# A change to a kernel

A Trainium2 kernel in Tile for eight cores. Each change is traced through the code before it is run; then its result is given, and at the end why.

## The inputs

From the reference program:

~~~python
kernel_name = 'mk_macaron_d1_jaxref_r8_8e3625'
~~~

The reference program's inputs, by name, type and shape, before any split over the cores:

~~~text
L0_attn_hidden_states: bfloat16 [8, 256, 128]
L0_attn_Wq: bfloat16 [128, 128]
L0_attn_Wk: bfloat16 [128, 128]
L0_attn_Wv: bfloat16 [128, 128]
L0_attn_Wg: bfloat16 [128, 128]
L0_attn_Wo: bfloat16 [128, 128]
L0_attn_lepe_w: bfloat16 [128, 1, 5]
L0_attn_lepe_b: bfloat16 [128]
L0_ffn_Wr: bfloat16 [128, 8]
L0_ffn_br: bfloat16 [8]
L0_ffn_W1: bfloat16 [8, 128, 512]
L0_ffn_b1: bfloat16 [8, 512]
L0_ffn_W2: bfloat16 [8, 512, 128]
L0_ffn_b2: bfloat16 [8, 128]
~~~

## The kernel

This version passes the check below.

~~~python
import numpy as np
import concourse.bass as bass
import concourse.tile as tile
from concourse import mybir
BF = mybir.dt.bfloat16
F32 = mybir.dt.float32
U32 = mybir.dt.uint32
ALU = mybir.AluOpType
ACTF = mybir.ActivationFunctionType
AX = mybir.AxisListType
ET = mybir.EngineType
P = 128
S = 256
E = 8
EPS = 1e-5
def input_shard_spec():
    return {"L0_attn_hidden_states": (("core_a", "core_b", "hbm"), None, None)}
def _tables():
    import ml_dtypes
    ident = np.eye(P, dtype=np.float32)
    rt = np.zeros((P, P), np.float32)
    for h in range(8):
        for j in range(8):
            rt[h * 16 + 8 + j, h * 16 + j] = -1.0
            rt[h * 16 + j, h * 16 + 8 + j] = 1.0
    inv = 1.0 / 10000.0 ** (np.arange(0, 16, 2, dtype=np.float32) / 16)
    fr = np.arange(S, dtype=np.float32)[:, None] * inv[None, :]
    emb = np.concatenate([fr, fr], axis=-1)
    cos, sin = np.cos(emb), np.sin(emb)
    cosT = np.tile(cos.T, (8, 1)) * 0.25
    sinT = np.tile(sin.T, (8, 1)) * 0.25
    tk = np.stack([cos, sin], axis=1).reshape(2, P, 32).transpose(1, 0, 2)
    tf = np.stack([cos[:, :8], sin[:, :8]], axis=1).reshape(2, P, 16).transpose(1, 0, 2)
    head = np.arange(P) // 16
    mask = (head[:, None] == head[None, :]).astype(np.float32)
    mask8 = (head[:, None] == np.arange(8)[None, :]).astype(np.float32)
    sel8 = ((np.arange(P) % 8)[:, None] == (np.arange(16) % 8)[None, :]).astype(np.float32)
    iota8 = np.tile(np.arange(8, dtype=np.float32), (P, 1))
    sub = ident.copy()
    sub[P - 1, :] = -1.0
    sub[P - 1, P - 1] = 0.0
    cb = np.concatenate([sub, ident, rt, tk.reshape(P, 64), mask], axis=1)
    cf = np.concatenate([iota8, ident, tf.reshape(P, 32), mask8, sel8, cosT, sinT], axis=1)
    return np.ascontiguousarray(cb.astype(ml_dtypes.bfloat16)), np.ascontiguousarray(cf.astype(np.float32))
def kernel(tc: tile.TileContext, ins: dict, outs: list) -> None:
    nc = tc.nc
    x_d = ins["L0_attn_hidden_states"]
    out = outs[0]
    cb_np, cf_np = _tables()
    cb_d = nc.inline_tensor(cb_np, name="cb")
    cf_d = nc.inline_tensor(cf_np, name="cf")
    with (
        tc.sbuf_pool(name="w", bufs=1) as wp,
        tc.sbuf_pool(name="a", bufs=1) as ap,
        tc.sbuf_pool(name="h", bufs=8) as hp,
        tc.psum_pool(name="ph", bufs=4) as php,
        tc.psum_pool(name="py", bufs=2) as pyp,
        tc.psum_pool(name="pm", bufs=1) as pmp,
        tc.psum_pool(name="pj", bufs=1) as pjp,
        tc.manual_schedule(engines={ET.PE, ET.DVE, ET.Activation, ET.SP, ET.Pool}),
    ):
        x = ap.tile([P, 2, P], BF, name="x")
        nc.sync.dma_start(out=x[:], in_=x_d[:, :, :].rearrange("o (t p) d -> p (o t) d", t=2))
        zt = wp.tile([P, 512], BF, name="zt")
        nc.vector.memset(zt[:], 0.0)
        b2 = wp.tile([P, P], BF, name="b2")
        nc.vector.memset(b2[:], 0.0)
        cb = wp.tile([P, cb_np.shape[1]], BF, name="cb")
        cf = wp.tile([P, cf_np.shape[1]], F32, name="cf")
        sub = cb[:, 0:128]
        ident = cb[:, 128:256]
        irt = cb[:, 128:384]
        tok_t = cb[:, 384:448]
        mask = cb[:, 448:576]
        iota8 = cf[:, 0:8]
        ident32 = cf[:, 8:136]
        tokf = cf[:, 136:168]
        mask8 = cf[:, 168:176]
        sel16 = cf[:, 176:192]
        trigT = cf[:, 192:704].rearrange("p (a s) -> p a s", a=2)
        W1r = wp.tile([P, E, 512], BF, name="W1r")
        W1b = wp.tile([P, E, 512], BF, name="W1b")
        W1 = wp.tile([P, E, 512], BF, name="W1")
        W2 = wp.tile([P, E, 4, P], BF, name="W2")
        w1_d = ins["L0_ffn_W1"]
        w2_d = ins["L0_ffn_W2"]
        wr_d = ins["L0_ffn_Wr"]
        Wrr = wp.tile([P, E], BF, name="Wrr")
        Wrb = wp.tile([P, E], BF, name="Wrb")
        Wrh = wp.tile([P, E], BF, name="Wrh")
        Wrl = wp.tile([P, E], BF, name="Wrl")
        Wraw = wp.tile([P, 5, P], BF, name="Wraw")
        lw = wp.tile([P, 5], BF, name="lw")
        lb = wp.tile([P, 1], BF, name="lb")
        nc.vector.memset(Wrb[:], 0.0)
        nc.scalar.dma_start(out=cb[:, 0:256], in_=cb_d[:, 0:256])
        nc.gpsimd.dma_start(out=Wrr[0 : P - 1, :], in_=wr_d[0 : P - 1, :])
        nc.gpsimd.dma_start(out=Wrr[P - 1 : P, :], in_=ins["L0_ffn_br"][:].rearrange("(o e) -> o e", o=1))
        nc.gpsimd.dma_start(out=Wrb[0 : P - 1, :], in_=wr_d[P - 1 : P, :].to_broadcast([P - 1, E]))
        nc.gpsimd.dma_start(
            out=W1[P - 1 : P, :, :], in_=ins["L0_ffn_b1"][:, :].rearrange("(o e) h -> o e h", o=1)
        )
        nc.gpsimd.dma_start(out=b2[0:E, :], in_=ins["L0_ffn_b2"][:, :])
        nc.gpsimd.dma_start(out=lw[:], in_=ins["L0_attn_lepe_w"][:, :, :].rearrange("c o k -> c (o k)"))
        nc.gpsimd.dma_start(out=lb[:], in_=ins["L0_attn_lepe_b"][:].rearrange("(c o) -> c o", o=1))
        def ld1(e):
            nc.sync.dma_start(out=W1r[:, e, :], in_=w1_d[e, :, :])
            if e != 3:
                nc.sync.dma_start(out=W1b[:, e, :], in_=w1_d[e, P - 1 : P, :].to_broadcast([P, 512]))
        def ld2(e):
            nc.sync.dma_start(out=W2[:, e, :, :], in_=w2_d[e, :, :].rearrange("(p c) d -> p c d", c=4))
        ld1(0)
        ld1(1)
        ld2(0)
        nc.sync.dma_start(out=cf[:, 0:8], in_=cf_d[:, 0:8])
        ld1(2)
        ld1(3)
        ld2(1)
        ld1(4)
        ld1(5)
        ld2(2)
        ld1(6)
        ld2(3)
        ld1(7)
        for e in range(4, E):
            ld2(e)
        for i, n in enumerate(("Wq", "Wk", "Wv", "Wg", "Wo")):
            nc.sync.dma_start(out=Wraw[:, i, :], in_=ins["L0_attn_" + n][:, :])
        nc.sync.dma_start(out=cb[:, 256:], in_=cb_d[:, 256:])
        nc.sync.dma_start(out=cf[:, 8:192], in_=cf_d[:, 8:192])
        nc.sync.dma_start(out=cf[:, 192:], in_=cf_d[:, 192:])
        ones = wp.tile([P, P], BF, name="ones")
        nc.vector.memset(ones[:], 1.0)
        ctok = wp.tile([P, 8], BF, name="ctok")
        nc.vector.memset(ctok[:], float(S) / P)
        epst = wp.tile([P, 1], F32, name="epst")
        nc.vector.memset(epst[:], EPS)
        xn1 = ap.tile([P, 2, P], BF, name="xn1")
        xn3 = ap.tile([P, 2, P], BF, name="xn3")
        nc.vector.memset(xn1[:, :, P - 1 :], 1.0)
        nc.vector.memset(xn3[:, :, P - 1 :], 1.0)
        aT = ap.tile([P, S + 4], BF, name="aT")
        nc.vector.memset(aT[:, 0:2], 0.0)
        nc.vector.memset(aT[:, 2 + S :], 0.0)
        junk = pjp.tile([P, 512], F32, name="junk")
        def warm(n, w=512):
            for _ in range(n):
                nc.tensor.matmul(junk[:, 0:w], lhsT=zt[:, 0:P], rhs=zt[:, 0:w], start=True, stop=True)
        def sub_w1(e):
            eng = nc.gpsimd if e in (5, 6) else nc.vector
            eng.tensor_tensor(
                out=W1[0 : P - 1, e, :], in0=W1r[0 : P - 1, e, :], in1=W1b[0 : P - 1, e, :], op=ALU.subtract
            )
        class LN:
            def __init__(self, nm, src, dst, width):
                self.src, self.dst, self.w = src, dst, width
                self.st = ap.tile([P, 2, 6], F32, name=nm + "st")
                self.mv = ap.tile([P, 2, 2], F32, name=nm + "mv")
                self.sd = ap.tile([P, 2], F32, name=nm + "sd")
                self.rs = ap.tile([P, 2], F32, name=nm + "rs")
            def stats(self, t):
                nc.vector.bn_stats(self.st[:, t, :], self.src[t])
            def aggr(self, t):
                nc.vector.bn_aggr(self.mv[:, t, :], self.st[:, t, :])
            def sqrt(self, t0, t1):
                nc.scalar.activation(self.sd[:, t0:t1], self.mv[:, t0:t1, 1], ACTF.Sqrt, bias=epst[:])
            def recip(self, t0, t1):
                nc.vector.reciprocal(self.rs[:, t0:t1], self.sd[:, t0:t1])
            def norm(self, t):
                nc.vector.tensor_scalar(
                    self.dst[:, t, 0 : self.w], self.src[t][:, 0 : self.w],
                    self.mv[:, t, 0:1], self.rs[:, t : t + 1], op0=ALU.subtract, op1=ALU.mult,
                )
        class Router:
            def __init__(self, nm, xT):
                self.xT = xT
                mk = lambda s, n, d=F32: ap.tile(s, d, name=nm + n)
                self.mx = mk([P, 2, E], "mx")
                self.ix = mk([P, 2, E], "ix", U32)
                self.th = mk([P, 2, E], "th")
                self.om = mk([P, 2, E + 1], "om")
                nc.vector.memset(self.om[:, :, E:], -2.0 * E)
                self.eq = mk([P, 2, E], "eq")
                self.sm = mk([P, 2], "sm")
                self.ixf = mk([P, 2], "ixf")
                self.gate = mk([P, 2, E], "gate")
                self.gb = mk([P, 2, P], "gb", BF)
                self.gT = mk([P, 2, P], "gT", BF)
                nc.vector.memset(self.gb[:], 0.0)
            def logits(self, ts):
                self.pl = (pmp if ts[0] == 0 else pjp).tile([P, 2, E], F32, name="pm" if ts[0] == 0 else "junk")
                for t in ts:
                    sl = self.xT[:, t * P : (t + 1) * P]
                    nc.tensor.matmul(self.pl[:, t, :], lhsT=sl, rhs=Wrh[:], start=True, stop=False)
                    nc.tensor.matmul(self.pl[:, t, :], lhsT=sl, rhs=Wrl[:], start=False, stop=True)
            def steps(self, ts, joint):
                r = slice(ts[0], ts[-1] + 1)
                n = len(ts)
                om, th, pl, sm, eq = self.om, self.th, self.pl, self.sm, self.eq
                bc = lambda v: v.rearrange("p (t o) -> p t o", o=1).to_broadcast([P, n, E])
                def top():
                    for t in ts:
                        nc.vector.max(self.mx[:, t, :], pl[:, t, :])
                    if joint:
                        for t in ts:
                            nc.vector.max_index(self.ix[:, t, :], self.mx[:, t, :], pl[:, t, :])
                        nc.vector.tensor_tensor(out=th[:, r, :], in0=pl[:, r, :], in1=bc(self.mx[:, r, 0]), op=ALU.subtract)
                def index():
                    if not joint:
                        for t in ts:
                            nc.vector.max_index(self.ix[:, t, :], self.mx[:, t, :], pl[:, t, :])
                def tanh():
                    if joint:
                        nc.scalar.activation(th[:, r, :], th[:, r, :], ACTF.Tanh, scale=-1.0)
                    else:
                        for t in ts:
                            nc.scalar.activation(
                                th[:, t, :], pl[:, t, :], ACTF.Tanh, bias=self.mx[:, t, 0:1], scale=-1.0
                            )
                def ixf():
                    nc.vector.tensor_copy(self.ixf[:, r], self.ix[:, r, 0])
                def equal():
                    nc.vector.tensor_tensor(
                        out=eq[:, r, :], in0=iota8.rearrange("p (o e) -> p o e", o=1).to_broadcast([P, n, E]),
                        in1=bc(self.ixf[:, r]), op=ALU.is_equal,
                    )
                def gates():
                    for dst in (self.gate[:, r, :], self.gb[:, r, 0:E]):
                        nc.vector.tensor_tensor(out=dst, in0=eq[:, r, :], in1=bc(sm[:, r]), op=ALU.mult)
                return [
                    top,
                    tanh,
                    index,
                    ixf,
                    equal,
                    lambda: nc.vector.tensor_scalar(om[:, r, 0:E], th[:, r, :], 0.25, 0.25, op0=ALU.mult, op1=ALU.add),
                    lambda: nc.vector.reciprocal(om[:, r, 0:E], om[:, r, 0:E]),
                    lambda: nc.vector.tensor_reduce(sm[:, r], om[:, r, :], axis=AX.X, op=ALU.add),
                    lambda: nc.vector.reciprocal(sm[:, r], sm[:, r]),
                    gates,
                ]
            def gT_pe(self, ts):
                self.pg = pmp.tile([P, 2, P], BF, name="pm")
                for t in ts:
                    nc.tensor.transpose(self.pg[:, t, :], self.gb[:, t, :], ident)
            def gT_ev(self, ts, copy=nc.vector.tensor_copy):
                a, b = ts[0], ts[-1] + 1
                copy(self.gT[:, a:b, :], self.pg[:, a:b, :])
            def b2_pe(self, ts):
                self.pbb = pmp.tile([P, 2, P], F32, name="pm")
                for t in ts:
                    nc.tensor.matmul(self.pbb[:, t, :], lhsT=self.gT[:, t, :], rhs=b2[:], start=True, stop=True)
            def b2_add(self, acc, ts):
                a, b = ts[0], ts[-1] + 1
                nc.vector.tensor_tensor(out=acc[:, a:b, :], in0=self.pbb[:, a:b, :], in1=acc[:, a:b, :], op=ALU.add)
        xT1 = ap.tile([P, S], BF, name="xT1")
        xT3 = ap.tile([P, S], BF, name="xT3")
        r1 = Router("r1", xT1)
        r3 = Router("r3", xT3)
        x1 = ap.tile([P, 2, P], F32, name="x1")
        ln1 = LN("l1", [x[:, 0, :], x[:, 1, :]], xn1, P - 1)
        warm(8)
        ln1.stats(0)
        ln1.stats(1)
        ln1.aggr(0)
        ln1.sqrt(0, 1)
        ln1.aggr(1)
        ln1.sqrt(1, 2)
        ln1.recip(0, 1)
        ln1.recip(1, 2)
        ln1.norm(0)
        ln1.norm(1)
        sub_w1(0)
        pt = pmp.tile([P, 2, P], BF, name="pm")
        for t in range(2):
            nc.tensor.transpose(pt[:, t, :], xn1[:, t, :], ident)
        warm(1, 256)
        wr32 = wp.tile([P, E], F32, name="wr32")
        nc.vector.tensor_tensor(out=wr32[:], in0=Wrr[:], in1=Wrb[:], op=ALU.subtract)
        for t in range(2):
            nc.vector.tensor_copy(xT1[:, t * P : (t + 1) * P], pt[:, t, :])
        nc.vector.tensor_scalar(Wrh[:], wr32[:], 0.5, None, op0=ALU.mult)
        sub_w1(1)
        nc.vector.scalar_tensor_tensor(Wrl[:], wr32[:], 0.5, Wrh[:], op0=ALU.mult, op1=ALU.subtract)
        hs = {}
        def up1(e):
            h = hp.tile([P, 4, S], BF, name="h1")
            for hf in range(2):
                ph = php.tile([P, 2, S], F32, name="ph")
                for c in range(2):
                    nc.tensor.matmul(
                        ph[:, c, :], lhsT=W1[:, e, 2 * hf + c :: 4], rhs=xT1[:], start=True, stop=True
                    )
                nc.scalar.activation(h[:, 2 * hf : 2 * hf + 2, :], ph[:], ACTF.Gelu)
            hs[e] = h
        def down1(e):
            h = hs.pop(e)
            py = (pmp if e == 2 else pyp).tile([P, 2, P], F32, name="pm" if e == 2 else "py")
            pz = pmp.tile([P, 2, P], F32, name="pm") if e == E - 1 else py
            for t in range(2):
                for c in range(4):
                    nc.tensor.matmul(
                        (py, pz)[t][:, t, :], lhsT=h[:, c, t * P : (t + 1) * P], rhs=W2[:, e, c, :],
                        start=(c == 0), stop=(c == 3),
                    )
            return py, pz
        def comb1(e, py, ts=(0, 1)):
            for t in ts:
                nc.vector.scalar_tensor_tensor(
                    x1[:, t, :], py[t][:, t, :], r1.gate[:, t, e : e + 1], (x if e == 0 else x1)[:, t, :],
                    op0=ALU.mult, op1=ALU.add,
                )
        diag = wp.tile([P, 5, P], BF, name="diag")
        W4 = wp.tile([P, 4, P], BF, name="W4")
        Wqo = wp.tile([P, 4, P], BF, name="Wqo")
        Wl = wp.tile([P, 4, P], BF, name="Wl")
        Wk32 = wp.tile([P, 2, P], F32, name="Wk32")
        up1(0)
        r1.logits((0, 1))
        st = r1.steps((0, 1), True)
        st[0]()
        st[1]()
        sub_w1(2)
        up1(1)
        st[2]()
        st[3]()
        ps3 = php.tile([P, 512], F32, name="ph")
        nc.tensor.matmul(ps3[:], lhsT=sub, rhs=W1r[:, 3, :], start=True, stop=True)
        nc.vector.tensor_copy(W1[0 : P - 1, 3, :], ps3[0 : P - 1, :])
        py0 = down1(0)
        up1(2)
        st[5]()
        st[4]()
        st[6]()
        sub_w1(4)
        for f in st[7:]:
            f()
        up1(3)
        py1 = down1(1)
        sub_w1(5)
        sub_w1(6)
        for j in range(5):
            nc.gpsimd.tensor_tensor(
                out=diag[:, j, :], in0=ident, in1=lw[:, j : j + 1].to_broadcast([P, P]), op=ALU.mult
            )
        comb1(0, py0)
        comb1(1, py1)
        for e in range(2, E):
            if e + 2 < E:
                up1(e + 2)
            if e == 5:
                r1.b2_pe((0, 1))
                r1.b2_add(x1, (0, 1))
            py = down1(e)
            if e < E - 1:
                comb1(e, py)
            if e == 2:
                sub_w1(7)
            if e == 3:
                r1.gT_pe((0, 1))
                r1.gT_ev((0, 1))
        pwa = php.tile([P, 4, P], F32, name="ph")
        nc.tensor.matmul(pwa[:, 0:2, :], lhsT=Wraw[:, 1, :], rhs=irt, start=True, stop=True)
        nc.tensor.matmul(pwa[:, 2, :], lhsT=Wraw[:, 2, :], rhs=ident, start=True, stop=True)
        nc.tensor.matmul(pwa[:, 3, :], lhsT=Wraw[:, 3, :], rhs=ident, start=True, stop=True)
        pwb = php.tile([P, 4, P], F32, name="ph")
        nc.tensor.matmul(pwb[:, 0:2, :], lhsT=Wraw[:, 0, :], rhs=irt, start=True, stop=True)
        nc.tensor.matmul(pwb[:, 2, :], lhsT=Wraw[:, 4, :], rhs=ident, start=True, stop=True)
        nc.tensor.matmul(pwb[:, 3, :], lhsT=Wraw[:, 2, :], rhs=diag[:, 4, :], start=True, stop=True)
        pwc = php.tile([P, 4, P], F32, name="ph")
        nc.tensor.matmul(pwc[:], lhsT=Wraw[:, 2, :], rhs=diag[:, 0:4, :], start=True, stop=True)
        xa = ap.tile([P, 2, P], F32, name="xa")
        ln2 = LN("l2", [x1[:, 0, :], x1[:, 1, :]], xa, P)
        comb1(E - 1, py, (0,))
        comb1(E - 1, py, (1,))
        ln2.stats(0)
        ln2.stats(1)
        ln2.aggr(0)
        ln2.sqrt(0, 1)
        ln2.aggr(1)
        ln2.sqrt(1, 2)
        ln2.recip(0, 1)
        ln2.recip(1, 2)
        ln2.norm(0)
        ln2.norm(1)
        nc.scalar.copy(W4[:], pwa[:])
        nc.scalar.copy(Wqo[:], pwb[:])
        warm(4, 512)
        warm(2, 256)
        pts = [pmp.tile([P, P], F32, name="pm"), pyp.tile([P, P], F32, name="py")]
        for t in range(2):
            nc.tensor.transpose(pts[t][:], xa[:, t, :], ident32)
        aTf = aT[:, 2 : 2 + S]
        aL = ap.tile([P, S], BF, name="aL")
        Cs = ap.tile([P, 2, 2, 8], BF, name="Cs")
        km = ap.tile([P, 2, 2, P], BF, name="km")
        vv = ap.tile([P, 2, P], BF, name="vv")
        kvb = ap.tile([P, P], BF, name="kvb")
        qm32 = ap.tile([P, 2, 2, P], F32, name="qm32")
        qmb = ap.tile([P, 2, 2, P], BF, name="qmb")
        qml = ap.tile([P, 2, 2, P], BF, name="qml")
        ks = ap.tile([P, 1], F32, name="ks")
        kj = ap.tile([P, 16], F32, name="kj")
        ksh = ap.tile([P, 8], BF, name="ksh")
        ksl = ap.tile([P, 8], BF, name="ksl")
        gS = ap.tile([P, S], BF, name="gS")
        lgT = ap.tile([P, S], BF, name="lgT")
        rec = ap.tile([P, 2, 8], F32, name="rec")
        ot = ap.tile([P, 2, P], BF, name="ot")
        oT = ap.tile([P, 2, P], BF, name="oT")
        tok = [slice(t * P, (t + 1) * P) for t in range(2)]
        nc.vector.tensor_copy(Wl[:], pwc[:])
        for t in range(2):
            nc.scalar.copy(aTf[:, tok[t]], pts[t][:])
            nc.vector.tensor_tensor(out=aL[:, tok[t]], in0=pts[t][:], in1=aTf[:, tok[t]], op=ALU.subtract)
        pCK = pyp.tile([P, 32], F32, name="py")
        pC = pCK[:, 0:16].rearrange("p (a j) -> p a j", a=2)
        def csum(t):
            nc.tensor.matmul(
                pCK[:, 0:16], lhsT=xa[:, t, :], rhs=tokf[:, t * 16 : t * 16 + 16], start=(t == 0), stop=(t == 1)
            )
        pk = []
        k32 = ap.tile([P, 2, P], F32, name="k32")
        def kproj(t):
            pkt = (php, pmp)[t].tile([P, 2, P], F32, name=("ph", "pm")[t])
            nc.tensor.matmul(pkt[:], lhsT=aTf[:, tok[t]], rhs=W4[:, 0:2, :], start=True, stop=True)
            pk.append(pkt)
        def kmul(t):
            if t:
                nc.scalar.copy(k32[:], pk[t][:])
            (nc.vector, nc.gpsimd)[t].tensor_tensor(
                out=km[:, t, :, :].rearrange("p a (h d) -> p a h d", h=8),
                in0=(pk[0], k32)[t][:].rearrange("p a (h d) -> p a h d", h=8),
                in1=tok_t[:, t * 32 : t * 32 + 32].rearrange("p (a o d) -> p a o d", a=2, o=1)
                .to_broadcast([P, 2, 8, 16]),
                op=ALU.mult,
            )
        pwo = [pjp.tile([P, P], F32, name="junk")]
        def resid(t):
            nc.tensor.matmul(pwo[t][:], lhsT=ident32, rhs=x1[:, t, :], start=True, stop=False)
        resid(0)
        csum(0)
        kproj(0)
        csum(1)
        kproj(1)
        nc.scalar.copy(Cs[:, :, 0, :], pC)
        kmul(0)
        kmul(1)
        nc.vector.tensor_tensor(out=Cs[:, :, 1, :], in0=pC, in1=Cs[:, :, 0, :], op=ALU.subtract)
        pv = pyp.tile([P, 2, P], F32, name="py")
        for t in range(2):
            pq = php.tile([P, 2, P], F32, name="ph")
            for a in range(2):
                nc.tensor.matmul(pq[:, a, :], lhsT=Wqo[:, a, :], rhs=aTf[:, tok[t]], start=True, stop=False)
                nc.tensor.matmul(pq[:, a, :], lhsT=Wqo[:, a, :], rhs=aL[:, tok[t]], start=False, stop=True)
            nc.vector.tensor_tensor(out=qm32[:, t, :, :], in0=pq[:], in1=trigT[:, :, tok[t]], op=ALU.mult)
            if t == 0:
                for u in range(2):
                    nc.tensor.matmul(pv[:, u, :], lhsT=aTf[:, tok[u]], rhs=W4[:, 2, :], start=True, stop=True)
                nc.scalar.copy(vv[:], pv[:])
            nc.scalar.copy(qmb[:, t, :, :], qm32[:, t, :, :])
        pg = php.tile([P, S], F32, name="ph")
        nc.tensor.matmul(pg[:], lhsT=W4[:, 3, :], rhs=aTf, start=True, stop=True)
        nc.scalar.copy(gS[:], pg[:])
        for a in range(2):
            nc.tensor.matmul(pCK[:, 16:32], lhsT=W4[:, a, :], rhs=Cs[:, a, :, :], start=(a == 0), stop=(a == 1))
        pl = php.tile([P, S], F32, name="ph")
        pn = [php.tile([P, P], F32, name="ph") for t in range(2)]
        pkv = pyp.tile([P, P], F32, name="py")
        def lepe(j):
            lhsT = Wl[:, j, :] if j < 4 else Wqo[:, 3, :]
            nc.tensor.matmul(pl[:], lhsT=lhsT, rhs=aT[:, j : j + S], start=(j == 0), stop=(j == 4))
        def vsum(t):
            for u in range(2):
                nc.tensor.matmul(pn[t][:], lhsT=ones[:], rhs=vv[:, u, :], start=(u == 0), stop=False)
        def kv(t):
            for a in range(2):
                nc.tensor.matmul(
                    pkv[:], lhsT=km[:, t, a, :], rhs=vv[:, t, :], start=(t + a == 0), stop=(t + a == 2)
                )
        lepe(0)
        lepe(1)
        kv(0)
        vsum(0)
        kv(1)
        lepe(2)
        lepe(3)
        lepe(4)
        vsum(1)
        nc.vector.scalar_tensor_tensor(
            kj[:], pCK[:, 16:32], 1.0, sel16, op0=ALU.mult, op1=ALU.mult, accum_out=ks[:]
        )
        nc.vector.tensor_scalar(ksh[:], mask8, ks[:], None, op0=ALU.mult)
        nc.vector.tensor_tensor(out=qml[:, 0, :, :], in0=qm32[:, 0, :, :], in1=qmb[:, 0, :, :], op=ALU.subtract)
        nc.vector.scalar_tensor_tensor(ksl[:], mask8, ks[:], ksh[:], op0=ALU.mult, op1=ALU.subtract)
        nc.gpsimd.tensor_tensor(out=qml[:, 1, :, :], in0=qm32[:, 1, :, :], in1=qmb[:, 1, :, :], op=ALU.subtract)
        nc.vector.tensor_tensor(out=kvb[:], in0=pkv[:], in1=mask, op=ALU.mult)
        pd = [pyp.tile([P, 8], F32, name="py"), pmp.tile([P, 8], F32, name="pm")]
        def num(t):
            for a in range(2):
                nc.tensor.matmul(pn[t][:], lhsT=qmb[:, t, a, :], rhs=kvb[:], start=False, stop=(a == 1))
        def den(t):
            nc.tensor.matmul(pd[t][:], lhsT=ones[:], rhs=ctok[:], start=True, stop=False)
            for q in (qmb, qml):
                for a in range(2):
                    nc.tensor.matmul(pd[t][:], lhsT=q[:, t, a, :], rhs=ksh[:], start=False, stop=False)
            for a in range(2):
                nc.tensor.matmul(pd[t][:], lhsT=qmb[:, t, a, :], rhs=ksl[:], start=False, stop=(a == 1))
        leb = ap.tile([P, S], BF, name="leb")
        nc.scalar.activation(leb[:], pl[:], ACTF.Identity, bias=lb[:])
        for t in range(2):
            nc.gpsimd.tensor_tensor(out=lgT[:, tok[t]], in0=leb[:, tok[t]], in1=gS[:, tok[t]], op=ALU.mult)
        x2 = ap.tile([P, 2, P], F32, name="x2")
        pwo.append(php.tile([P, P], F32, name="ph"))
        den(0)
        num(0)
        num(1)
        den(1)
        resid(1)
        po = [pyp.tile([P, P], BF, name="py"), pyp.tile([P, P], BF, name="py")]
        ln3 = LN("l3", [p[:] for p in pwo], xn3, P - 1)
        for t in range(2):
            nc.vector.reciprocal(rec[:, t, :], pd[t][:])
        for t in range(2):
            nc.vector.tensor_tensor(
                out=ot[:, t, :].rearrange("p (h d) -> p h d", h=8),
                in0=pn[t][:].rearrange("p (h d) -> p h d", h=8),
                in1=rec[:, t, :].rearrange("p (h o) -> p h o", o=1).to_broadcast([P, 8, 16]),
                op=ALU.mult,
            )
            nc.tensor.transpose(po[t][:], ot[:, t, :], ident)
        for t in range(2):
            nc.tensor.matmul(pwo[t][:], lhsT=lgT[:, tok[t]], rhs=Wqo[:, 2, :], start=False, stop=False)
        for t in range(2):
            nc.vector.tensor_tensor(out=oT[:, t, :], in0=po[t][:], in1=gS[:, tok[t]], op=ALU.mult)
            nc.tensor.matmul(pwo[t][:], lhsT=oT[:, t, :], rhs=Wqo[:, 2, :], start=False, stop=True)
        junk = php.tile([P, 512], F32, name="ph")
        warm(5)
        ln3.stats(0)
        ln3.aggr(0)
        ln3.sqrt(0, 1)
        ln3.stats(1)
        ln3.aggr(1)
        ln3.sqrt(1, 2)
        ln3.recip(0, 1)
        ln3.norm(0)
        ln3.recip(1, 2)
        x3 = ap.tile([P, 2, P], F32, name="x3")
        x3b = ap.tile([P, 2, P], F32, name="x3b")
        x3c = ap.tile([P, P], F32, name="x3c")
        pt0 = pmp.tile([P, P], BF, name="pm")
        nc.tensor.transpose(pt0[:], xn3[:, 0, :], ident)
        nc.vector.tensor_copy(x2[:, 0, :], pwo[0][:])
        nc.vector.tensor_copy(xT3[:, 0:P], pt0[:])
        ln3.norm(1)
        nc.vector.tensor_copy(x2[:, 1, :], pwo[1][:])
        hs2 = {}
        def up2(u):
            t, e = divmod(u, E)
            h = hp.tile([P, 4, P], BF, name="h2")
            ph = php.tile([P, 4, P], F32, name="ph")
            for c in range(4):
                nc.tensor.matmul(
                    ph[:, c, :], lhsT=W1[:, e, c::4], rhs=xT3[:, t * P : (t + 1) * P], start=True, stop=True
                )
            hs2[u] = h, ph
            if u != 1:
                up2_act(u)
        def up2_act(u):
            h, ph = hs2[u]
            nc.scalar.activation(h[:], ph[:], ACTF.Gelu)
        def down2(u):
            t, e = divmod(u, E)
            h, _ = hs2.pop(u)
            if u == 2 or (u >= 11 and u % 4 == 3):
                py = pmp.tile([P, P], F32, name="pm")
            elif u >= 5 and u % 4 == 1:
                py = pjp.tile([P, P], F32, name="junk")
            else:
                py = pyp.tile([P, P], F32, name="py")
            for c in range(4):
                nc.tensor.matmul(py[:], lhsT=h[:, c, :], rhs=W2[:, e, c, :], start=(c == 0), stop=(c == 3))
            return py
        mine = [ap.tile([P, P], BF, name=f"mine{t}") for t in range(2)]
        every0 = ap.tile([64, 8, 2 * P], BF, name="every0")
        every1 = [ap.tile([32, 8, 2 * P], BF, name=f"every1{h}") for h in range(2)]
        def comb2(u, py):
            t, e = divmod(u, E)
            g = r3.gate[:, t, e : e + 1]
            if e == 1:
                nc.vector.tensor_scalar(x3b[:, t, :], py[:], g, None, op0=ALU.mult)
                return
            acc = x3b if e % 2 == 1 else x3
            nc.vector.scalar_tensor_tensor(
                x3c[:] if u == 2 * E - 1 else acc[:, t, :], py[:], g, (x2 if e == 0 else acc)[:, t, :], op0=ALU.mult, op1=ALU.add
            )
        def join(t, out):
            nc.vector.tensor_tensor(out=out, in0=x3[:, t, :], in1=x3c[:] if t else x3b[:, t, :], op=ALU.add)
        def store(t, h, every, q):
            n = 2 * every.shape[0]
            lo = t * P + h * n
            q.dma_start(
                out=out[:, lo : lo + n, :].rearrange("r (p a) d -> p r (a d)", a=2), in_=every[:]
            )
        def bcast(cc, every, src, sem):
            return cc.remote_dma_broadcast_einops(
                every[:], src, remote_sem=sem, repeat="R (p a) f -> S p R (a f)", sizes={"a": 2}
            )
        def send(t):
            if t == 0:
                with tc.collective(replica_groups=[list(range(8))], shared_outs=[every0[:]], sems=1) as cc:
                    (recv,) = cc.sems
                    inc = bcast(cc, every0, mine[0][:], recv)
                    cc.wait_inc(recv, inc, acquire=[every0[:]])
                store(0, 0, every0, nc.sync)
                return
            with tc.collective(replica_groups=[list(range(8))], shared_outs=[e[:] for e in every1], sems=2) as cc:
                incs = [bcast(cc, every1[h], mine[1][h * 64 : h * 64 + 64, :], cc.sems[h]) for h in range(2)]
                for h in range(2):
                    cc.wait_inc(cc.sems[h], incs[h], acquire=[every1[h][:]])
            for h in range(2):
                store(1, h, every1[h], nc.sync)
        up2(0)
        r3.logits((0,))
        s0 = r3.steps((0,), False)
        up2(1)
        pt1 = pyp.tile([P, P], BF, name="py")
        nc.tensor.transpose(pt1[:], xn3[:, 1, :], ident)
        s0[0]()
        s0[2]()
        s0[1]()
        up2_act(1)
        s0[3]()
        nc.vector.tensor_copy(xT3[:, P:], pt1[:])
        s0[4]()
        up2(2)
        up2(3)
        r3.logits((1,))
        s1 = r3.steps((1,), False)
        ups = {u: (u + 4,) for u in range(3, 8)} | {8: (12, 13), 9: (14,), 10: (15,)}
        s0[5]()
        s1[0]()
        s0[6]()
        s1[2]()
        s1[1]()
        pys = []
        for u in range(3):
            pys.append(down2(u))
            up2(u + 4)
        s0[7]()
        s1[3]()
        s0[8]()
        s1[4]()
        s0[9]()
        comb2(0, pys[0])
        s1[5]()
        comb2(1, pys[1])
        s1[6]()
        comb2(2, pys[2])
        s1[7]()
        for u in range(3, 2 * E):
            py = down2(u)
            for n in ups.get(u, ()):
                up2(n)
            if u == 5:
                r3.gT_pe((0, 1))
            if u == 7:
                r3.b2_pe((0, 1))
            comb2(u, py)
            if u == 3:
                s1[8]()
            if u == 4:
                s1[9]()
            if u == 5:
                r3.gT_ev((0, 1))
            if u == 7:
                r3.b2_add(x3, (0,))
                r3.b2_add(x2, (1,))
                join(0, mine[0][:])
                send(0)
        join(1, mine[1][:])
        send(1)
~~~

## The check

Each version is built for the chip and then run in the instruction-level simulator with its race detector on. The run must end, and the outputs must be finite and agree with the reference within bounds. A version can fail by a data race, a semaphore race, a deadlock, NaN or inf, wrong values, a read of memory that it has not written, or a refusal by the build. The simulator fills memory that was never written with NaN and refuses most reads of bytes that still belong to an earlier tile. Tile gives a tile its slot at its first write; tiles of one tag take their slots in the order in which the code first writes them, while other ready work may be reordered; a deadlock over slots is found when the kernel is built.

## Change 1, to the kernel above

~~~diff
--- before.py
+++ after.py
@@ -239,15 +239,15 @@
                     lambda: nc.vector.reciprocal(sm[:, r], sm[:, r]),
                     gates,
                 ]
-            def gT_pe(self, ts):
-                self.pg = pmp.tile([P, 2, P], BF, name="pm")
+            def gT_pe(self, ts, pool=pmp, name="pm"):
+                self.pg = pool.tile([P, 2, P], BF, name=name)
                 for t in ts:
                     nc.tensor.transpose(self.pg[:, t, :], self.gb[:, t, :], ident)
             def gT_ev(self, ts, copy=nc.vector.tensor_copy):
                 a, b = ts[0], ts[-1] + 1
                 copy(self.gT[:, a:b, :], self.pg[:, a:b, :])
-            def b2_pe(self, ts):
-                self.pbb = pmp.tile([P, 2, P], F32, name="pm")
+            def b2_pe(self, ts, pool=pmp, name="pm"):
+                self.pbb = pool.tile([P, 2, P], F32, name=name)
                 for t in ts:
                     nc.tensor.matmul(self.pbb[:, t, :], lhsT=self.gT[:, t, :], rhs=b2[:], start=True, stop=True)
             def b2_add(self, acc, ts):
@@ -295,19 +295,21 @@
             hs[e] = h
         def down1(e):
             h = hs.pop(e)
-            py = (pmp if e == 2 else pyp).tile([P, 2, P], F32, name="pm" if e == 2 else "py")
-            pz = pmp.tile([P, 2, P], F32, name="pm") if e == E - 1 else py
+            if e % 2:
+                py = [pjp.tile([P, P], F32, name="junk"), pmp.tile([P, P], F32, name="pm")]
+            else:
+                py = [pyp.tile([P, P], F32, name="py") for t in range(2)]
             for t in range(2):
                 for c in range(4):
                     nc.tensor.matmul(
-                        (py, pz)[t][:, t, :], lhsT=h[:, c, t * P : (t + 1) * P], rhs=W2[:, e, c, :],
+                        py[t][:], lhsT=h[:, c, t * P : (t + 1) * P], rhs=W2[:, e, c, :],
                         start=(c == 0), stop=(c == 3),
                     )
-            return py, pz
+            return py
         def comb1(e, py, ts=(0, 1)):
             for t in ts:
                 nc.vector.scalar_tensor_tensor(
-                    x1[:, t, :], py[t][:, t, :], r1.gate[:, t, e : e + 1], (x if e == 0 else x1)[:, t, :],
+                    x1[:, t, :], py[t][:], r1.gate[:, t, e : e + 1], (x if e == 0 else x1)[:, t, :],
                     op0=ALU.mult, op1=ALU.add,
                 )
         diag = wp.tile([P, 5, P], BF, name="diag")
@@ -348,17 +350,16 @@
         for e in range(2, E):
             if e + 2 < E:
                 up1(e + 2)
-            if e == 5:
-                r1.b2_pe((0, 1))
+            if e == 2:
+                r1.gT_pe((0, 1), php, "ph")
+                r1.gT_ev((0, 1))
+            if e == 3:
+                r1.b2_pe((0, 1), php, "ph")
                 r1.b2_add(x1, (0, 1))
+                sub_w1(7)
             py = down1(e)
             if e < E - 1:
                 comb1(e, py)
-            if e == 2:
-                sub_w1(7)
-            if e == 3:
-                r1.gT_pe((0, 1))
-                r1.gT_ev((0, 1))
         pwa = php.tile([P, 4, P], F32, name="ph")
         nc.tensor.matmul(pwa[:, 0:2, :], lhsT=Wraw[:, 1, :], rhs=irt, start=True, stop=True)
         nc.tensor.matmul(pwa[:, 2, :], lhsT=Wraw[:, 2, :], rhs=ident, start=True, stop=True)
@@ -385,6 +386,7 @@
         ln2.norm(1)
         nc.scalar.copy(W4[:], pwa[:])
         nc.scalar.copy(Wqo[:], pwb[:])
+        junk = php.tile([P, 512], F32, name="ph")
         warm(4, 512)
         warm(2, 256)
         pts = [pmp.tile([P, P], F32, name="pm"), pyp.tile([P, P], F32, name="py")]
@@ -520,8 +522,10 @@
         po = [pyp.tile([P, P], BF, name="py"), pyp.tile([P, P], BF, name="py")]
         ln3 = LN("l3", [p[:] for p in pwo], xn3, P - 1)
         for t in range(2):
+            nc.tensor.matmul(pwo[t][:], lhsT=lgT[:, tok[t]], rhs=Wqo[:, 2, :], start=False, stop=False)
+        def recip(t):
             nc.vector.reciprocal(rec[:, t, :], pd[t][:])
-        for t in range(2):
+        def over(t):
             nc.vector.tensor_tensor(
                 out=ot[:, t, :].rearrange("p (h d) -> p h d", h=8),
                 in0=pn[t][:].rearrange("p (h d) -> p h d", h=8),
@@ -529,11 +533,15 @@
                 op=ALU.mult,
             )
             nc.tensor.transpose(po[t][:], ot[:, t, :], ident)
-        for t in range(2):
-            nc.tensor.matmul(pwo[t][:], lhsT=lgT[:, tok[t]], rhs=Wqo[:, 2, :], start=False, stop=False)
-        for t in range(2):
+        def project(t):
             nc.vector.tensor_tensor(out=oT[:, t, :], in0=po[t][:], in1=gS[:, tok[t]], op=ALU.mult)
             nc.tensor.matmul(pwo[t][:], lhsT=oT[:, t, :], rhs=Wqo[:, 2, :], start=False, stop=True)
+        recip(0)
+        over(0)
+        recip(1)
+        project(0)
+        over(1)
+        project(1)
         junk = php.tile([P, 512], F32, name="ph")
         warm(5)
         ln3.stats(0)
~~~

### Trace

1. The diff, hunk by hunk.
   - `gT_pe` and `b2_pe` gain `pool=pmp, name="pm"`.
   - `down1` now makes two `[P, P]` F32 tiles: odd `e` takes `junk` (pjp) plus `pm`, even `e` takes two `py`. It returns the list, and `comb1` reads `py[t][:]`.
   - In the loop, gT moves to `e == 2` and b2 to `e == 3`, both in `ph`; `sub_w1(7)` moves to `e == 3`.
   - `junk = php.tile(...)` is added before `warm(4, 512)`.
   - In the attention tail, the `lgT` matmuls move ahead of the reciprocals. The rest becomes `recip`, `over`, `project`, called as recip0, over0, recip1, project0, over1, project1.

2. Names. The defaults `pmp` and `"pm"` are evaluated in a class body nested in `kernel`, where `pmp` is already bound. `r3.gT_pe((0, 1))` and `r3.b2_pe((0, 1))` keep the defaults. The loop's last `py` is the list from `down1(7)`, and `comb1(E - 1, py, (0,))` reads `py[0][:]`, shape `[P, P]`. That matches the `[P, P]` slice of `x1`. `pz` has no remaining reader. The local `recip` does not touch `LN.recip`, which is reached as an attribute.

3. Bank count. The pools hold 4 `ph`, 2 `py`, 1 `pm` and 1 `junk`, which is 8 banks, unchanged. A `[P, P]` F32 tile is 512 bytes per partition and `[P, 2, P]` is 1024 bytes, each within one 2 KiB bank. No SBUF tile is added.

4. Tag `junk`: does `down1(1)` overwrite a tile still in use? The initial tile is written by `warm(8)` and `warm(1, 256)`, both earlier on the tensor queue, and nobody reads it. The next call, `warm(4, 512)`, looks up the closure variable `junk` at call time, after it has been rebound to the `php` tile. So the old tile has no access after `down1(1)`. Order of first writes: initial, `down1(1)`, 3, 5, 7, `pwo[0]`. `down1(3)` waits for `comb1(1, py1)` t=0, emitted before the loop. `down1(5)` waits for `comb1(3)`. `down1(7)` waits for `comb1(5)`. `pwo[0]` in `resid(0)` waits for `comb1(E - 1, py, (0,))`, far above. Every release precedes its waiter in program order, so this tag gives no cycle.

5. Tag `pm`: `pt`, then `r1.pl`, then `down1(1)[1]`, 3, 5, 7, then `pts[0]`. `pt` is released by the `xT1` copies. Who still reads `r1.pl` when `down1(1)` writes? With `joint=True`, `top` does max, max_index and the subtract; `tanh` reads `th`; `index` does nothing. `st[0]()` is emitted well before `py1 = down1(1)`. The last one, `down1(7)[1]`, is freed by `comb1(E - 1, py, (1,))`, which precedes the `xa` normalisation that the transposes into `pts` need. Closed.

6. Tag `py`, 2 slots. `down1(0)` takes both. `down1(2)` waits for `comb1(0, py0)`, emitted before the loop. `down1(4)` waits for `comb1(2)` and `down1(6)` for `comb1(4)`, each emitted in an earlier trip. `pts[1]` waits for `comb1(6)`. No trip needs a third slot. `comb1(0)` needs the gate from `st[9]`, which the `st[7:]` loop runs earlier.

7. Tag `ph`, trip e=2. `up1(4)` writes two tiles freed by its Gelu. `gT_pe` then writes one, read by `gT_ev` on the vector engine. Could the tensor engine stall for ever there? The transposes need `gb`, written in `gates` before the loop, and `ident`, loaded by `cb[:, 0:256]`. `gT_ev` sits behind `comb1(0)` and `comb1(1)`, which need only the earlier `down1(0)` and `down1(1)`. Trip e=3: `up1(5)`, then `b2_pe` reads `gT` (written in trip 2) and `b2`. `b2_add` follows `comb1(2)` on the vector queue and needs no later matmul. Trips 4 and 5 only run `up1(6)` and `up1(7)` with Gelu releases. No cycle.

8. Values of the moved work. `x1` is first written by `comb1(0)` from `x`, before `b2_add` at e=3, so no unwritten accumulator is read. The bias is added once to each token tile. `sub_w1(7)` is emitted in trip 3 on the vector engine; its reader `up1(7)` is in trip 5 (5+2). `W1r` and `W1b` for 7 are loaded by `ld1(7)`. Tile adds the dependency.

9. Accumulation bits. Each `down1` group is c=0 with start, c=3 with stop, t=0 completed before t=1, and now in separate banks. The Trainium skill's PSUM page says the first matmul clears bits over the whole bank and quadrants; no other open group shares these banks. The two `gT_pe` transposes share a bank, but transposes overwrite and nothing accumulates. bf16 output matches bf16 `gb`.

10. Warm tile in `ph`. Before it come `pwa`, `pwb`, `pwc`, so it is the fourth slot, free once the `up1(7)`, gT and b2 users are released. Next `ph` is `kproj(0)`: it waits for a release such as `nc.scalar.copy(W4[:], pwa[:])`, `Wqo` from `pwb`, or the end of the warm matmuls; all are emitted earlier. `pwc` is freed by the `Wl` copy, also earlier. Later long-lived tiles `pl`, `pn[0]`, `pn[1]`, `pwo[1]` make four, with `pk[0]`, the `pq` tiles and `pg` released before by `kmul(0)`, the `qm32` products and the `gS` copy. The second `junk` takes `pl`'s slot after `leb`. Closed.

11. Attention tail. Do the early `lgT` matmuls accumulate correctly? `resid(0)` and `resid(1)` open the two `pwo` groups with start before them; the stop remains in `project`. `lgT` comes from GpSimd, out of SBUF `leb` and `gS`, with no dependence on the reciprocals.
   Queue orders: vector runs rec0, ot0, rec1, oT0, ot1, oT1; tensor runs T0, M0, T1, M1. oT0 waits T0, which waits ot0. M0 waits oT0. ot1 waits rec1 and `pn[1]`, both already served. T1 follows M0 and waits ot1. This drains.

12. Slots for `po`: `po[0]` is first written in T0, `po[1]` in T1. At T0, one `py` slot held `pCK` or `pkv`, released by `kj` or `kvb`; the other holds `pd[0]`, released by recip0. `po[1]` therefore needs only earlier reads. `pd[1]` in `pm` is freed by recip1, before `pt0`. In `project`, `oT` has one PSUM input, `po`, and SBUF `gS`. `comb1` likewise has PSUM `py` and SBUF `x1`, so the one-PSUM-input limit of the PSUM page holds.

13. Weighing. No fault follows from the traced lines. The riskiest access is `down1(1)` taking the `junk` and `pm` banks; the rebinding `junk = php.tile(...)` before `warm(4, 512)` and the joint branch of `top` close it. The forecast is a pass.

Verdict before the run: it passes the check (chance of passing: 91 in 100).

### Result

The version passed the check.

## Why change 1 passed

A near version deadlocked:

~~~text
concourse.bass_interp.DeadlockException: Deadlock detected!
Tile junk_327 (needed by I-329, InstMatmult from kernel.py::304) is waiting for a slot of tag 'junk' (without tag= or offset=, a tile's tag is its name) of pool 'pj' (bufs=1); all of that tag's slots are held by junk_190.
If the tiles on a line above must be live at the same time, raise bufs= for their tag or give some of them another tag.
Core 0, ins I-330, InstMatmult from kernel.py::304 deadlocked waiting for instruction I-329, InstMatmult from kernel.py::304 to start in instruction I-330
[cut]
~~~

From that version to this one:

~~~diff
--- before.py
+++ after.py
@@ -387,4 +387,5 @@
         nc.scalar.copy(W4[:], pwa[:])
         nc.scalar.copy(Wqo[:], pwb[:])
+        junk = php.tile([P, 512], F32, name="ph")
         warm(4, 512)
         warm(2, 256)
~~~

The easiest place to break is the single slot of tag `junk` in pool `pj`. After the change `down1` takes it for odd `e` with `pjp.tile([P, P], F32, name="junk")`, first in `py1 = down1(1)`. The initial `junk` tile must have had its last use by then. `warm` looks up `junk` when it is called, so `junk = php.tile([P, 512], F32, name="ph")` before `warm(4, 512)` sends those matmuls to a `ph` tile. The initial tile's last writers are then `warm(8)` and `warm(1, 256)`, both issued before `down1(1)`.

The near version differs by that line only. There `warm(4, 512)` and `warm(2, 256)` still write the initial tile, so it cannot be released until they run. They stand behind the matmuls of `down1(1)` on the tensor queue, and those need the slot. The message says so: `junk_327`, needed by I-329, waits for a slot held by `junk_190`, and I-330 waits for I-329. Counted from the header of the diff's `down1` hunk, line 304 is the `nc.tensor.matmul(` of `down1`; the message does not give `e`, but `down1(1)` is the first call to ask for the slot.

The rule, which the message bears out: one slot serves one live tile, and a tile lives until its last access. In the passing kernel above, `pwo[0]` was the next `junk` tile, first written after those warm-ups.

On a chip. No chip run of this version is shown, and a pass in the simulator leaves that open.

The trace in hindsight. The forecast was right. Step 4 decided it: it found that `warm` uses the name bound at the call, and that the initial tile "has no access after `down1(1)`". The near version's deadlock confirms that this rebinding carries the result. Step 10 also checked that the new tile has a `ph` slot, the fourth after `pwa`, `pwb` and `pwc`. The pass settles, for the build and simulator, the slot orders of steps 5 to 7 and 12 and the queue order of step 11.

To carry over. When a change gives a one-slot PSUM tag a new user, list every later access to the old tile, including those a helper such as `warm` makes through a captured name. Check that each is issued before the new tile's first write, or that the name is rebound first.
